# A change to a kernel

A Trainium2 kernel in Tile. Each change is traced through the code before it is run; then its result is given, and at the end why.

## The reference

~~~python
import numpy as np
import jax
import jax.numpy as jnp
def _softmax(x, axis=-1):
    return jax.nn.softmax(x, axis=axis)
def _gelu(x):
    return jax.nn.gelu(x, approximate=True)
def _silu(x):
    return jax.nn.silu(x)
def _sigmoid(x):
    return jax.nn.sigmoid(x)
def _layernorm(x, axis=-1, eps=1e-5):
    m = jnp.mean(x, axis=axis, keepdims=True)
    v = jnp.var(x, axis=axis, keepdims=True)
    return (x - m) / jnp.sqrt(v + eps)
def _scatter_add(tgt, idx, src, axis=0):
    return tgt.at[idx].add(src)
def _segment_sum(src, seg, n):
    return jax.ops.segment_sum(src, seg, n)
kernel_name = 'mk_conv_preact_d2_conv_nchw768_ffd36f'
def setup_inputs(seed: int = 0):
    np.random.seed(seed)
    _w = jnp.asarray
    def _rec_inputs():
        import jax
        import jax.numpy as jnp
        _gk = jax.random.key(seed)
        x = -0.0001538 + 1 * jax.random.normal(jax.random.fold_in(_gk, 1), (8, 768, 32, 32), jnp.float32)
        return x
    x = _rec_inputs()
    def _L0_conv_setup():
        import jax, jax.numpy as jnp
        import numpy as np
        NUM_HEADS = 12
        key = jax.random.key(seed)
        k1, k2, k3 = jax.random.split(key, 3)
        B, C, H, W = (8, 768, 32, 32)
        x = jax.random.normal(k1, (B, C, H, W), dtype=jnp.float32)
        W_qkv = jax.random.normal(k2, (3 * C, C), dtype=jnp.float32) * C ** (-0.5)
        W_proj = jax.random.normal(k3, (C, C), dtype=jnp.float32) * C ** (-0.5)
        b_proj = jnp.zeros((C,), dtype=jnp.float32)
        return {'x': x, 'W_qkv': W_qkv, 'W_proj': W_proj, 'b_proj': b_proj}
    _L0_conv_all = _L0_conv_setup()
    _L0_conv_in = {k: v for k, v in _L0_conv_all.items() if k in ('W_qkv', 'W_proj', 'b_proj', )}
    del _L0_conv_all
    def _L1_conv_setup():
        import jax, jax.numpy as jnp
        import numpy as np
        K = 7
        PAD = K // 2
        EPS = 1e-12
        def _offsets():
            offs = []
            offs += [(i, i) for i in range(K)]
            offs += [(i, K // 2) for i in range(K)]
            offs += [(i, K - 1 - i) for i in range(K)]
            offs += [(K // 2, i) for i in range(K)]
            return offs
        key = jax.random.key(seed)
        k1, k2, k3 = jax.random.split(key, 3)
        B, C, H, W = (8, 768, 64, 64)
        OUT_C = 768
        feature = jax.random.normal(k1, (B, C, H, W), dtype=jnp.float32)
        conv_w = jax.random.normal(k2, (OUT_C, C + 4 * K), dtype=jnp.float32) * 0.02
        conv_b = jax.random.normal(k3, (OUT_C,), dtype=jnp.float32) * 0.02
        return {'feature': feature, 'conv_w': conv_w, 'conv_b': conv_b}
    _L1_conv_all = _L1_conv_setup()
    _L1_conv_in = {k: v for k, v in _L1_conv_all.items() if k in ('conv_w', 'conv_b', )}
    del _L1_conv_all
    return {
        "x": x,
        "L0_conv_W_qkv": _L0_conv_in["W_qkv"],
        "L0_conv_W_proj": _L0_conv_in["W_proj"],
        "L0_conv_b_proj": _L0_conv_in["b_proj"],
        "L1_conv_conv_w": _L1_conv_in["conv_w"],
        "L1_conv_conv_b": _L1_conv_in["conv_b"],
    }
def reference(x, L0_conv_W_qkv, L0_conv_W_proj, L0_conv_b_proj, L1_conv_conv_w, L1_conv_conv_b):
    import jax
    import jax.numpy as jnp
    def _L0_conv_ref(x, W_qkv, W_proj, b_proj):
        import jax, jax.numpy as jnp
        import numpy as np
        NUM_HEADS = 12
        B, C, H, W = x.shape
        N = H * W
        nh = NUM_HEADS
        hd = C // nh
        scale = hd ** (-0.5)
        x_flat = jnp.swapaxes(x.reshape(B, C, N), 1, 2)
        qkv = x_flat @ W_qkv.T
        qkv = qkv.reshape(B, N, 3, nh, hd).transpose(2, 0, 3, 1, 4)
        q, k, v = (qkv[0], qkv[1], qkv[2])
        var_v = jnp.var(v, axis=-1, ddof=1, keepdims=True)
        var_k = jnp.var(k, axis=-1, ddof=1, keepdims=True)
        scores = var_v @ jnp.swapaxes(var_k, -2, -1) * scale
        attn = jax.nn.softmax(scores, axis=-1)
        out = attn @ v
        out = jnp.swapaxes(out, 1, 2).reshape(B, N, C)
        out = out @ W_proj.T + b_proj
        return jnp.swapaxes(out, 1, 2).reshape(B, C, H, W)
    def _L1_conv_ref(feature, conv_w, conv_b):
        import jax, jax.numpy as jnp
        import numpy as np
        K = 7
        PAD = K // 2
        EPS = 1e-12
        def _offsets():
            offs = []
            offs += [(i, i) for i in range(K)]
            offs += [(i, K // 2) for i in range(K)]
            offs += [(i, K - 1 - i) for i in range(K)]
            offs += [(K // 2, i) for i in range(K)]
            return offs
        b, c, h, w = feature.shape
        norm = jnp.sqrt(jnp.sum(feature * feature, axis=1, keepdims=True))
        feat_n = feature / jnp.maximum(norm, EPS)
        feat_pad = jnp.pad(feat_n, ((0, 0), (0, 0), (PAD, PAD), (PAD, PAD)))
        corr = jnp.stack([jnp.sum(feat_pad[:, :, r:h + r, cc:w + cc] * feat_n, axis=1) for r, cc in _offsets()], axis=1)
        x = jnp.concatenate([feature, corr], axis=1)
        out = jnp.einsum('bchw,oc->bohw', x, conv_w) + conv_b[None, :, None, None]
        return out
    def _gn(v, G=32, eps=1e-5):
        B_, C_, H_, W_ = v.shape
        g = v.reshape(B_, G, C_ // G, H_, W_)
        m = jnp.mean(g, axis=(2, 3, 4), keepdims=True)
        s = jnp.var(g, axis=(2, 3, 4), keepdims=True)
        return ((g - m) / jnp.sqrt(s + eps)).reshape(v.shape)
    def _ln_c(v, eps=1e-6):
        m = jnp.mean(v, axis=1, keepdims=True)
        s = jnp.var(v, axis=1, keepdims=True)
        return (v - m) / jnp.sqrt(s + eps)
    def _ln_t(v, eps=1e-5):
        m = jnp.mean(v, axis=-1, keepdims=True)
        s = jnp.var(v, axis=-1, keepdims=True)
        return (v - m) / jnp.sqrt(s + eps)
    def _to_tokens(v):
        B_, C_, H_, W_ = v.shape
        return v.reshape(B_, C_, H_ * W_).transpose(0, 2, 1)
    def _from_tokens(t, like):
        B_, C_, H_, W_ = like.shape
        return t.transpose(0, 2, 1).reshape(B_, C_, H_, W_)
    x = x + _L0_conv_ref(_gn(x), L0_conv_W_qkv, L0_conv_W_proj, L0_conv_b_proj)
    x = x + _L1_conv_ref(_gn(x), L1_conv_conv_w, L1_conv_conv_b)
    return x
~~~

## The kernel

This version passes the check below.

~~~python
import concourse.bass as bass
import concourse.tile as tile
from concourse import bass_isa, mybir
from concourse._compat import with_exitstack
from concourse.masks import make_identity
F32 = mybir.dt.float32
AF = mybir.ActivationFunctionType
ALU = mybir.AluOpType
AX = mybir.AxisListType
PSUM = bass.MemoryType.PSUM
DRAM = bass.MemoryType.DRAM
P = 128
NB, C, H, W = 8, 768, 32, 32
N = H * W
J = C // P
NH, HD = 12, 64
HP = NH // 2
MT = N // P
HF = N // 2
GN_EPS = 1e-5
NORM_EPS2 = 1e-24
STEP = (33, 32, 31, 1)
PAD = 99
WIN = P + PAD
ROW = PAD + N + PAD
NCORR = 28
NROW = 14
CHUNKS = 2
EX = 6
LEAD, TAIL = 12.0, 14.0
NORM_AT = 2
def windows(ap, *dims):
    return bass.AP(tensor=ap.tensor, offset=ap.offset, ap=[list(d) for d in dims])
class Later:
    def __init__(self):
        self.units, self.jobs = 0, []
    def after(self, n, job):
        self.jobs.append((self.units + n, len(self.jobs), job))
    def unit(self):
        self.units += 1
        self._run(self.units)
    def _run(self, until):
        while due := sorted((j for j in self.jobs if j[0] <= until), key=lambda j: j[:2]):
            for j in due:
                self.jobs.remove(j)
                j[2]()
    def flush(self):
        self._run(1 << 30)
@with_exitstack
def two_layers(ctx, tc, x, wkv, wproj, bproj, wconv, wcorr, bconv, out):
    nc = tc.nc
    def pool(name, bufs, **kw):
        return ctx.enter_context(tc.tile_pool(name=name, bufs=bufs, **kw))
    const = pool("const", 1)
    xnpool = pool("xnpool", 1)
    x1pool = pool("x1pool", 1)
    fpool = pool("fpool", 1)
    vopool = pool("vopool", HP)
    o0pool = pool("o0pool", 1)
    wpool = pool("wpool", 2)
    bcpool = pool("bcpool", 4)
    expool = pool("expool", EX)
    rdpool = pool("rdpool", 1)
    junkpool = pool("junkpool", 1)
    wk = pool("wk", 3)
    uvpool = pool("uvpool", 2)
    st = pool("st", 1)
    mm = pool("mm", 3, space=PSUM)
    avp = pool("avp", 2, space=PSUM)
    smp = pool("smp", 1, space=PSUM)
    dpool = pool("dpool", 4, space=DRAM)
    dconst = pool("dconst", 1, space=DRAM)
    ctx.enter_context(tc.manual_schedule())
    later = Later()
    def work(shape, name):
        return wk.tile(shape, F32, tag="wk", name=name)
    def psum(shape, name):
        return mm.tile(shape, F32, tag="mm", name=name)
    def small(name):
        return smp.tile([P, 512], F32, tag="sm", name=name)
    xv = x.rearrange("b (p j) n -> b p j n", j=J)
    ov = out.rearrange("b (p j) n -> b p j n", j=J)
    def load(pl, tag, b):
        t = pl.tile([P, J, N], F32, tag=tag, name=f"{tag}{b}")
        for j in range(J):
            nc.sync.dma_start(out=t[:, j, :], in_=xv[b, :, j, :])
        return t
    kinds = {"k": wkv[:, :, 0:C], "v": wkv[:, :, C : 2 * C], "p": wproj, "c": wconv}
    uses = ["k", "v"]
    for b in range(NB + 1):
        uses += ["c"] * (b > 0) + ["k"] * (b + 1 < NB) + ["p"] * (b < NB) + ["v"] * (b + 1 < NB)
    loaded = []
    def load_weights(engine=None):
        if len(loaded) < len(uses):
            kind = uses[len(loaded)]
            w = wpool.tile([P, J * C], F32, tag="w", name=f"w{kind}{len(loaded)}")
            src = kinds[kind]
            if kind in "kv":
                w3 = w.rearrange("p (j c) -> p j c", j=J)
                for j in range(J):
                    (engine or nc.sync).dma_start(out=w3[:, j, :], in_=src[:, j, :])
            else:
                nc.sync.dma_start(out=w.rearrange("p (a i m) -> p a i m", a=J, i=J), in_=src)
            loaded.append((kind, w))
    used = []
    def weights(kind):
        used.append(kind)
        at, w = loaded[len(used) - 1]
        assert at == kind
        return w.rearrange("p (j c) -> p j c", j=J) if kind in "kv" else w.rearrange("p (a i m) -> p a i m", a=J, i=J)
    xn = load(xnpool, "xn", 0)
    load_weights(nc.scalar)
    load_weights(nc.scalar)
    ident = const.tile([P, P], F32, name="ident")
    make_identity(nc, ident)
    group = const.tile([P, P // 4, 4], F32, name="group")
    nc.gpsimd.memset(group, 0.25)
    for base, sign in ((0, 1), (3, -1)):
        nc.gpsimd.affine_select(
            out=group, in_=group, compare_op=ALU.is_ge, fill=0.0, base=base,
            pattern=[[-4 * sign, P // 4], [0, 4]], channel_multiplier=sign,
        )
    group_m = group.rearrange("p g r -> p (g r)")
    mask = const.tile([P, 4, 3], F32, name="mask")
    nc.gpsimd.memset(mask, 1.0)
    for q in range(0, P, W):
        for line, base, cm in ((0, W - 2, -1), (2, -1, 1), (3, W - 2, -1)):
            nc.gpsimd.affine_select(
                out=mask[q : q + W, line, :], in_=mask[q : q + W, line, :], compare_op=ALU.is_ge,
                fill=0.0, base=base, pattern=[[-1, 3]], channel_multiplier=cm,
            )
    mask_m = mask.rearrange("p l j -> p (l j)")
    neghalf = const.tile([P, 4], F32, name="neghalf")
    nc.gpsimd.memset(neghalf, -0.5)
    wcorr_sb = const.tile([P, J, P], F32, name="wcorr_sb")
    nc.gpsimd.memset(wcorr_sb, 0.0)
    cs = const.tile([P, 2, HF], F32, name="cs")
    nc.gpsimd.memset(cs, 0.0)
    bproj_sb = const.tile([P, J], F32, name="bproj_sb")
    bconv_sb = const.tile([P, J], F32, name="bconv_sb")
    nc.sync.dma_start(out=bproj_sb, in_=bproj)
    nc.sync.dma_start(out=bconv_sb, in_=bconv)
    nc.sync.dma_start(out=wcorr_sb[0:NCORR, :, :], in_=wcorr)
    rows = [dconst.tile([NROW, ROW], F32, name=f"rows{i}") for i in range(2)]
    zero = work([NROW, 2 * PAD], "zero")
    nc.vector.memset(zero, 0.0)
    for r in rows:
        nc.sync.dma_start(out=r[:, 0:PAD], in_=zero[:, 0:PAD])
        nc.sync.dma_start(out=r[:, PAD + N : ROW], in_=zero[:, PAD : 2 * PAD])
    def gn_tile(name):
        return st.tile([P, 2 * J, 6], F32, tag="bn", bufs=2, name=name)
    def gn_stats(bn, t, j, hf):
        nc.vector.bn_stats(out=bn[:, 2 * j + hf, :], in_=t[:, j, hf * HF : (hf + 1) * HF])
    class Norm:
        def __init__(self, bn, name):
            self.name = name
            self.mv = st.tile([P, 2], F32, tag="mv", bufs=2, name=f"mv{name}")
            nc.vector.bn_aggr(out=self.mv, in_=bn)
        def means(self):
            name, mv = self.name, self.mv
            pm = small(f"pm{name}")
            nc.tensor.matmul(pm[:, 0:1], lhsT=group_m, rhs=mv[:, 0:1], start=True, stop=True)
            self.mean = st.tile([P, 1], F32, tag="mean", bufs=2, name=f"mean{name}")
            nc.vector.tensor_copy(self.mean, pm[:, 0:1])
            d = st.tile([P, 1], F32, tag="d", name=f"d{name}")
            nc.vector.tensor_tensor(d, mv[:, 0:1], self.mean, ALU.subtract)
            self.e = st.tile([P, 1], F32, tag="e", bufs=2, name=f"e{name}")
            nc.vector.scalar_tensor_tensor(self.e, d, d, mv[:, 1:2], ALU.mult, ALU.add)
        def spreads(self):
            name = self.name
            pv = small(f"pv{name}")
            nc.tensor.matmul(pv[:, 0:1], lhsT=group_m, rhs=self.e, start=True, stop=True)
            ve = st.tile([P, 1], F32, tag="ve", name=f"ve{name}")
            nc.vector.tensor_scalar(ve, pv[:, 0:1], GN_EPS, None, ALU.add)
            self.rstd = st.tile([P, 1], F32, tag="rstd", bufs=2, name=f"rstd{name}")
            nc.gpsimd.tensor_tensor(self.rstd, ve, neghalf[:, 0:1], ALU.pow)
        def apply(self, to, src):
            for j in range(J):
                nc.vector.tensor_scalar(to[:, j, :], src[:, j, :], self.mean, self.rstd, ALU.subtract, ALU.mult)
    def first_norm(b, xn):
        bn = gn_tile(f"bn1_{b}")
        for j in range(J):
            for hf in range(2):
                gn_stats(bn, xn, j, hf)
        norm = Norm(bn, f"a{b}")
        later.after(1, norm.means)
        later.after(2, norm.spreads)
        later.after(3, lambda: norm.apply(xn, xn))
    def head_m2(bn, m2, name):
        n = bn.shape[1]
        d = st.tile([P, 48], F32, tag="hd", name=f"hd{name}")
        s = st.tile([P, 48], F32, tag="hs", name=f"hs{name}")
        nc.vector.tensor_tensor(d[:, :n], bn[:, :, 1], bn[:, :, 4], ALU.subtract)
        nc.vector.tensor_tensor(s[:, :n], bn[:, :, 2], bn[:, :, 5], ALU.add)
        nc.vector.tensor_tensor(d[:, :n], d[:, :n], d[:, :n], ALU.mult)
        nc.vector.scalar_tensor_tensor(m2, d[:, :n], float(HD // 4), s[:, :n], ALU.mult, ALU.add)
    def to_rows(cols, dr, name):
        pt = small(f"pt{name}")
        for q in range(4):
            nc.tensor.transpose(pt[0:NH, q * P : (q + 1) * P], cols[:, q, :], ident)
        rs = work([NH, HF], f"rs{name}")
        nc.vector.tensor_copy(rs, pt[0:NH, :])
        nc.sync.dma_start(out=dr, in_=rs)
    class Keys:
        def __init__(self, b, xn):
            self.b, self.xn = b, xn
            self.km2 = st.tile([P, MT, NH], F32, tag="km2", name=f"km2_{b}")
        def group(self, n):
            t, half = n // 2, n % 2
            b = self.b
            if n == 0:
                self.w = weights("k")
            if n % 8 == 0:
                self.bn = st.tile([P, 4 * NH, 6], F32, tag="hbn", name=f"kbn{b}_{n}")
            ps = psum([P, 384], f"k{b}_{n}")
            for j in range(J):
                nc.tensor.matmul(
                    ps, lhsT=self.xn[:, j, t * P : (t + 1) * P], rhs=self.w[:, j, half * 384 : half * 384 + 384],
                    start=j == 0, stop=j == J - 1,
                )
            for h in range(HP):
                nc.vector.bn_stats(out=self.bn[:, t % 4 * NH + half * HP + h, :], in_=ps[:, h * HD : (h + 1) * HD])
            if n % 8 == 7:
                g = n // 8
                head_m2(self.bn, self.km2[:, 4 * g : 4 * g + 4, :].rearrange("p t h -> p (t h)"), f"k{b}_{g}")
            if n == 2 * MT - 1:
                load_weights()
                self.spread()
        def spread(self):
            b, km2 = self.b, self.km2
            top = st.tile([P, NH], F32, tag="top", name=f"top{b}")
            nc.vector.tensor_reduce(top, km2.rearrange("p t h -> p h t"), AX.X, ALU.max)
            most = st.tile([P, NH], F32, tag="most", name=f"most{b}")
            nc.gpsimd.partition_all_reduce(most, top, P, bass_isa.ReduceOp.max)
            self.dr = dpool.tile([NH, N], F32, tag="keys", name=f"dk{b}")
            later.after(1, lambda: self.finish(most))
        def finish(self, most):
            b = self.b
            nk = self.nk = st.tile([P, MT, NH], F32, tag="nk", bufs=2, name=f"nk{b}")
            for t in range(MT):
                nc.vector.tensor_tensor(nk[:, t, :], self.km2[:, t, :], most, ALU.subtract)
            nc.vector.tensor_scalar(nk, nk, HD ** -0.5 / (HD - 1) ** 2, None, ALU.mult)
            for g in range(2):
                later.after(1 + g, lambda g=g: to_rows(
                    nk[:, 4 * g : 4 * g + 4, :], self.dr[:, g * HF : (g + 1) * HF], f"nk{b}_{g}"
                ))
    class Values:
        def __init__(self, b, xn):
            self.b, self.xn = b, xn
            self.vt = [vopool.tile([P, MT, 2, HD], F32, tag="vo", name=f"v{b}_{hp}") for hp in range(HP)]
            self.dr = dpool.tile([NH, N], F32, tag="spread", name=f"dr{b}")
            self.m2 = st.tile([P, MT, NH], F32, tag="vm2", name=f"vm2_{b}")
        def group(self, n):
            t, half = n // 2, n % 2
            b, vt = self.b, self.vt
            if n == 0:
                self.w = weights("v")
            if n % 8 == 0:
                self.bn = st.tile([P, 4 * NH, 6], F32, tag="hbn", name=f"vbn{b}_{n}")
            ps = psum([P, 384], f"v{b}_{n}")
            for j in range(J):
                nc.tensor.matmul(
                    ps, lhsT=self.xn[:, j, t * P : (t + 1) * P], rhs=self.w[:, j, half * 384 : half * 384 + 384],
                    start=j == 0, stop=j == J - 1,
                )
            for i in range(3):
                hp = 3 * half + i
                nc.scalar.copy(vt[hp][:, t, :, :], ps[:, i * P : (i + 1) * P].rearrange("p (e d) -> p e d", e=2))
                for e in range(2):
                    nc.vector.bn_stats(out=self.bn[:, t % 4 * NH + 2 * hp + e, :], in_=vt[hp][:, t, e, :])
            if n % 8 == 7:
                g = n // 8
                m2 = self.m2[:, 4 * g : 4 * g + 4, :]
                head_m2(self.bn, m2.rearrange("p t h -> p (t h)"), f"v{b}_{g}")
                later.after(1, lambda: to_rows(m2, self.dr[:, g * HF : (g + 1) * HF], f"vm{b}_{g}"))
            if n == 2 * MT - 1:
                load_weights()
    class Pair:
        def __init__(self, b, hp, keys, values, ot):
            self.b, self.hp, self.nk, self.vt, self.m2, self.ot = b, hp, keys.nk, values.vt[hp], values.m2, ot
            self.bk, self.bc = [self.rows(r, n) for r, n in ((keys.dr, "bk"), (values.dr, "bc"))]
            self.av = avp.tile([P, 2, HF], F32, tag="av", name=f"av{b}_{hp}")
            self.sums = st.tile([P, 2, MT], F32, tag="sums", bufs=2, name=f"sums{b}_{hp}")
        def rows(self, dram, name):
            out = []
            for e in range(2):
                h = 2 * self.hp + e
                bc = bcpool.tile([P, N], F32, tag="bc", name=f"{name}{self.b}_{h}")
                nc.sync.dma_start(out=bc, in_=windows(dram[h : h + 1, :], (0, P), (1, N)))
                out.append(bc)
            return out
        def tokens(self, ts):
            b, hp = self.b, self.hp
            for t in ts:
                exs = []
                for e in range(2):
                    h = 2 * hp + e
                    ex = expool.tile([P, N], F32, tag="ex", name=f"ex{b}_{h}_{t}")
                    nc.scalar.activation(ex, self.bc[e], AF.Exp, scale=self.nk[:, t, h : h + 1])
                    exs.append(ex)
                for e in range(2):
                    h = 2 * hp + e
                    junk = junkpool.tile([P, N], mybir.dt.bfloat16, tag="junk", name=f"junk{b}_{h}_{t}")
                    nc.scalar.activation(
                        junk, self.bk[e], AF.Exp, scale=self.m2[:, t, h : h + 1], accum_out=self.sums[:, e, t : t + 1]
                    )
                for hf in range(2):
                    for e in range(2):
                        nc.tensor.matmul(
                            self.av[e * HD : (e + 1) * HD, hf, :], lhsT=self.vt[:, t, e, :],
                            rhs=exs[e][:, hf * HF : (hf + 1) * HF], start=t == 0, stop=t == MT - 1,
                        )
        def invert(self):
            self.inv = st.tile([P, 2 * MT], F32, tag="inv", bufs=2, name=f"inv{self.b}_{self.hp}")
            nc.vector.reciprocal(self.inv, self.sums.rearrange("p e t -> p (e t)"))
        def spread(self):
            b, hp = self.b, self.hp
            pt = small(f"it{b}_{hp}")
            nc.tensor.transpose(pt[0 : 2 * MT, 0:P], self.inv, ident)
            row = work([2 * MT, P], f"ir{b}_{hp}")
            nc.vector.tensor_copy(row, pt[0 : 2 * MT, 0:P])
            dr = dpool.tile([2 * MT, P], F32, tag="inv", name=f"di{b}_{hp}")
            nc.sync.dma_start(out=dr, in_=row)
            self.rd = rdpool.tile([P, N], F32, tag="rd", name=f"rd{b}_{hp}")
            for e in range(2):
                nc.sync.dma_start(
                    out=self.rd[e * HD : (e + 1) * HD, :], in_=windows(dr[e * MT : e * MT + 1, :], (0, HD), (1, N))
                )
        def finish(self):
            for hf in range(2):
                at = slice(hf * HF, (hf + 1) * HF)
                nc.vector.tensor_tensor(self.ot[:, at], self.av[:, hf, :], self.rd[:, at], ALU.mult)
    class Project:
        def __init__(self, b, ots, x1):
            self.b, self.ots, self.x1 = b, ots, x1
            self.bn = gn_tile(f"bn2_{b}")
        def group(self, n):
            hf, i = n // J, n % J
            if n == 0:
                self.w = weights("p")
            ps = psum([P, HF], f"pr{self.b}_{n}")
            for hp in range(HP):
                nc.tensor.matmul(
                    ps, lhsT=self.w[:, hp, i, :], rhs=self.ots[hp][:, hf * HF : (hf + 1) * HF],
                    start=hp == 0, stop=hp == HP - 1,
                )
            to = self.x1[:, i, hf * HF : (hf + 1) * HF]
            nc.vector.scalar_tensor_tensor(to, ps, bproj_sb[:, i : i + 1], to, ALU.add, ALU.add)
            gn_stats(self.bn, self.x1, i, hf)
            if n == 2 * J - 1:
                load_weights()
    class Corr:
        def __init__(self, b, f):
            self.b, self.f = b, f
        def gram(self, t):
            b, f = self.b, self.f
            if t % 4 == 0:
                self.dd = st.tile([P, 4, NROW - 1], F32, tag="dd", bufs=2, name=f"dd{b}_{t}")
            n = min(WIN, N - t * P)
            ps = psum([P, WIN], f"gr{b}_{t}")
            for j in range(J):
                nc.tensor.matmul(
                    ps[:, :n], lhsT=f[:, j, t * P : (t + 1) * P], rhs=f[:, j, t * P : t * P + n],
                    start=j == 0, stop=j == J - 1,
                )
            if n < WIN:
                nc.vector.memset(ps[:, n:WIN], 0.0)
            for k, o in enumerate([0] + [s * j for s in STEP for j in (1, 2, 3)]):
                sc = st.tile([P, P], F32, tag="sc", name=f"sc{b}_{t}_{k}")
                nc.vector.tensor_tensor_reduce(
                    out=sc, in0=ps[:, o : o + P], in1=ident, scale=1.0, scalar=0.0,
                    op0=ALU.mult, op1=ALU.add, accum_out=self.dd[:, t % 4, k : k + 1],
                )
            if t % 4 == 3:
                self.scale(t // 4, self.dd)
        def scale(self, hf, dd):
            b = self.b
            m = st.tile([P, 4], F32, tag="m", name=f"m{b}_{hf}")
            nc.vector.tensor_scalar(m, dd[:, :, 0], NORM_EPS2, None, ALU.max)
            rn = st.tile([P, 4], F32, tag="rn", name=f"rn{b}_{hf}")
            nc.gpsimd.tensor_tensor(rn, m, neghalf, ALU.pow)
            def columns():
                dn = st.tile([P, 4, NROW], F32, tag="dn", bufs=2, name=f"dn{b}_{hf}")
                nc.vector.tensor_copy(dn[:, :, 0], rn)
                nc.vector.tensor_tensor(dn[:, :, 13], dd[:, :, 0], rn, ALU.mult)
                for q in range(4):
                    nc.vector.scalar_tensor_tensor(
                        dn[:, q, 1:13], dd[:, q, 1:13], rn[:, q : q + 1], mask_m, ALU.mult, ALU.mult
                    )
                later.after(1, lambda: to_dram(dn))
            def to_dram(dn):
                pt = small(f"ct{b}_{hf}")
                for q in range(4):
                    nc.tensor.transpose(pt[0:NROW, q * P : (q + 1) * P], dn[:, q, :], ident)
                cr = work([NROW, HF], f"cr{b}_{hf}")
                nc.vector.tensor_copy(cr, pt[0:NROW, :])
                nc.sync.dma_start(out=rows[b % 2][:, PAD + hf * HF : PAD + (hf + 1) * HF], in_=cr)
                if hf == 1:
                    self.gather()
            later.after(1, columns)
        def gather(self, hf=0):
            b, r = self.b, rows[self.b % 2]
            at = PAD + hf * HF
            u, v = [uvpool.tile([NCORR, HF], F32, tag="uv", name=f"{n}{b}_{hf}") for n in "uv"]
            nc.sync.dma_start(out=u[0:12, :], in_=r[1:13, at : at + HF])
            nc.sync.dma_start(out=v[12:28, :], in_=windows(r[0:1, at:], (0, 16), (1, HF)))
            nc.sync.dma_start(out=u[24:28, :], in_=windows(r[13:14, at:], (0, 4), (1, HF)))
            for line, s in enumerate(STEP):
                k = 3 * line
                nc.sync.dma_start(out=v[k : k + 3, :], in_=windows(r[0:1, at + s :], (s, 3), (1, HF)))
                nc.sync.dma_start(
                    out=u[12 + k : 15 + k, :], in_=windows(r[1 + k : 2 + k, at - s :], (ROW - s, 3), (1, HF))
                )
            def product():
                nc.vector.tensor_tensor(cs[0:NCORR, hf, :], u, v, ALU.mult)
                if hf == 0:
                    self.gather(1)
            later.after(2, product)
    class Conv:
        def __init__(self, b, f, x1):
            self.b, self.f, self.x1 = b, f, x1
        def group(self, n):
            hf, i = n // J, n % J
            at = slice(hf * HF, (hf + 1) * HF)
            if n == 0:
                self.w = weights("c")
            ps = psum([P, HF], f"cv{self.b}_{n}")
            for j in range(J):
                nc.tensor.matmul(ps, lhsT=self.w[:, j, i, :], rhs=self.f[:, j, at], start=j == 0, stop=False)
            nc.tensor.matmul(ps, lhsT=wcorr_sb[:, i, :], rhs=cs[:, hf, :], start=False, stop=True)
            to = self.x1[:, i, at]
            nc.vector.scalar_tensor_tensor(to, ps, bconv_sb[:, i : i + 1], to, ALU.add, ALU.add)
            if i == J - 1:
                nc.sync.dma_start(out=ov[self.b, :, :, at], in_=self.x1[:, :, at])
            if n == 2 * J - 1:
                load_weights()
    def run(units):
        for u in units:
            u()
            later.unit()
    first_norm(0, xn)
    later.flush()
    x1 = load(x1pool, "x1", 0)
    keys = Keys(0, xn)
    run([lambda n=n: keys.group(n) for n in range(2 * MT)])
    values = Values(0, xn)
    run([lambda n=n: values.group(n) for n in range(2 * MT)])
    f = None
    for b in range(NB + 1):
        rest, mine, ots = [], [], []
        normed = b + 1 >= NB
        if b:
            corr = Corr(b - 1, f)
            rest += [(2.3, lambda t=t: corr.gram(t)) for t in range(MT)]
            conv = Conv(b - 1, f, x1)
            rest += [(6.0, lambda n=n: conv.group(n)) for n in range(2 * J)]
        if b + 1 < NB:
            xn = load(xnpool, "xn", b + 1)
            next_keys = Keys(b + 1, xn)
            for n in range(2 * MT):
                def key_unit(n=n):
                    next_keys.group(n)
                rest.append((3.9, key_unit))
        if b < NB:
            for hp in range(HP):
                if hp == 0:
                    ots.append(o0pool.tile([P, N], F32, tag="o0", name=f"o0_{b}"))
                else:
                    ots.append(values.vt[hp - 1].rearrange("p t r d -> p (t r d)"))
                for c in range(CHUNKS):
                    mine.append((hp, c))
        total = sum(w for w, _ in rest)
        lead, tail = (LEAD, TAIL) if b else (0.0, TAIL)
        done = 0.0
        def is_normed():
            nonlocal normed
            normed = True
        def others(until):
            nonlocal done
            while rest and done < until and (normed or rest[0][1].__name__ != "key_unit"):
                w, u = rest.pop(0)
                run([u])
                done += w
        others(lead)
        for k, (hp, c) in enumerate(mine):
            if c == 0:
                pair = Pair(b, hp, keys, values, ots[hp])
            per = MT // CHUNKS
            run([lambda: pair.tokens(range(c * per, (c + 1) * per))])
            if c == CHUNKS - 1:
                pair.invert()
                later.after(1, pair.spread)
                later.after(3, pair.finish)
            if not normed and k == NORM_AT:
                first_norm(b + 1, xn)
                later.after(3, is_normed)
            others(lead + (k + 1) * max(0.0, total - lead - tail) / len(mine))
        others(1e9)
        later.flush()
        if b:
            x1 = load(x1pool, "x1", b) if b < NB else None
        if b < NB:
            project = Project(b, ots, x1)
            run([lambda n=n: project.group(n) for n in range(2 * J)])
            norm = Norm(project.bn, f"b{b}")
            later.after(1, norm.means)
            later.after(2, norm.spreads)
            f = fpool.tile([P, J, N], F32, tag="f", name=f"f{b}")
            later.after(3, lambda: norm.apply(f, x1))
            if b + 1 < NB:
                keys = next_keys
                values = Values(b + 1, xn)
                run([lambda n=n: values.group(n) for n in range(2 * MT)])
            else:
                later.flush()
def kernel(**inputs):
    import numpy as _np
    import concourse.bacc as _bacc
    from concourse.bass_utils import run_bass_kernel_spmd as _run
    a = {k: _np.asarray(v) for k, v in inputs.items()}
    lines, ahead = range(4), range(1, 4)
    order = [7 * l + 3 + j for l in lines for j in ahead]
    order += [7 * l + 3 - j for l in lines for j in ahead]
    order += [7 * l + 3 for l in lines]
    w = a["L1_conv_conv_w"]
    arrays = {
        "x": a["x"].reshape(NB, C, N),
        "wkv": a["L0_conv_W_qkv"][C:].T.reshape(P, J, 2 * C),
        "wproj": a["L0_conv_W_proj"].reshape(P, J, HP, P).transpose(3, 2, 1, 0),
        "bproj": a["L0_conv_b_proj"].reshape(P, J),
        "wconv": w[:, :C].reshape(P, J, P, J).transpose(2, 3, 1, 0),
        "wcorr": w[:, C:][:, order].reshape(P, J, NCORR).transpose(2, 1, 0),
        "bconv": a["L1_conv_conv_b"].reshape(P, J),
    }
    arrays = {f"in_{k}_dram": _np.ascontiguousarray(v) for k, v in arrays.items()}
    nc = _bacc.Bacc("TRN2", target_bir_lowering=False, num_devices=1)
    args = [
        nc.dram_tensor(k, v.shape, mybir.dt.from_np(v.dtype), kind="ExternalInput").ap() for k, v in arrays.items()
    ]
    args.append(nc.dram_tensor("out_0_dram", (NB, C, N), F32, kind="ExternalOutput").ap())
    with tile.TileContext(nc) as tc:
        two_layers(tc, *args)
    r = _run(nc, [arrays], core_ids=[0])
    return r.results[0]["out_0_dram"].reshape(NB, C, H, W)
~~~

## The check

Each version is built for the chip and then run in the instruction-level simulator with its race detector on. The run must end, and the outputs must be finite and agree with the reference within bounds. A version can fail by a data race, a semaphore race, a deadlock, NaN or inf, wrong values, a read of memory that it has not written, or a refusal by the build. The simulator fills memory that was never written with NaN and refuses most reads of bytes that still belong to an earlier tile. Tile gives a tile its slot at its first write; tiles of one tag take their slots in the order in which the code first writes them, while other ready work may be reordered; a deadlock over slots is found when the kernel is built.

## Change 1, to the kernel above

~~~diff
--- before.py
+++ after.py
@@ -28,24 +28,25 @@
 CHUNKS = 2
 EX = 6
 LEAD, TAIL = 12.0, 14.0
-NORM_AT = 2
+NORM_AT = 1
 def windows(ap, *dims):
     return bass.AP(tensor=ap.tensor, offset=ap.offset, ap=[list(d) for d in dims])
 class Later:
     def __init__(self):
-        self.units, self.jobs = 0, []
-    def after(self, n, job):
-        self.jobs.append((self.units + n, len(self.jobs), job))
-    def unit(self):
-        self.units += 1
-        self._run(self.units)
-    def _run(self, until):
-        while due := sorted((j for j in self.jobs if j[0] <= until), key=lambda j: j[:2]):
-            for j in due:
-                self.jobs.remove(j)
-                j[2]()
+        self.now, self.count, self.jobs = 0.0, 0, []
+    def after(self, us, job):
+        self.count += 1
+        self.jobs.append((self.now + us, self.count, job))
+    def pass_time(self, us):
+        until = self.now + us
+        while due := [j for j in self.jobs if j[0] <= until]:
+            j = min(due, key=lambda j: j[:2])
+            self.jobs.remove(j)
+            self.now = max(self.now, j[0])
+            j[2]()
+        self.now = until
     def flush(self):
-        self._run(1 << 30)
+        self.pass_time(1e6)
 @with_exitstack
 def two_layers(ctx, tc, x, wkv, wproj, bproj, wconv, wcorr, bconv, out):
     nc = tc.nc
@@ -72,6 +73,7 @@
     dconst = pool("dconst", 1, space=DRAM)
     ctx.enter_context(tc.manual_schedule())
     later = Later()
+    ready = set()
     def work(shape, name):
         return wk.tile(shape, F32, tag="wk", name=name)
     def psum(shape, name):
@@ -183,9 +185,12 @@
             for hf in range(2):
                 gn_stats(bn, xn, j, hf)
         norm = Norm(bn, f"a{b}")
-        later.after(1, norm.means)
-        later.after(2, norm.spreads)
-        later.after(3, lambda: norm.apply(xn, xn))
+        later.after(3.0, norm.means)
+        later.after(6.0, norm.spreads)
+        def apply():
+            norm.apply(xn, xn)
+            ready.add(("xn", b))
+        later.after(8.0, apply)
     def head_m2(bn, m2, name):
         n = bn.shape[1]
         d = st.tile([P, 48], F32, tag="hd", name=f"hd{name}")
@@ -233,7 +238,7 @@
             most = st.tile([P, NH], F32, tag="most", name=f"most{b}")
             nc.gpsimd.partition_all_reduce(most, top, P, bass_isa.ReduceOp.max)
             self.dr = dpool.tile([NH, N], F32, tag="keys", name=f"dk{b}")
-            later.after(1, lambda: self.finish(most))
+            later.after(3.0, lambda: self.finish(most))
         def finish(self, most):
             b = self.b
             nk = self.nk = st.tile([P, MT, NH], F32, tag="nk", bufs=2, name=f"nk{b}")
@@ -241,7 +246,7 @@
                 nc.vector.tensor_tensor(nk[:, t, :], self.km2[:, t, :], most, ALU.subtract)
             nc.vector.tensor_scalar(nk, nk, HD ** -0.5 / (HD - 1) ** 2, None, ALU.mult)
             for g in range(2):
-                later.after(1 + g, lambda g=g: to_rows(
+                later.after(3.0 + 2 * g, lambda g=g: to_rows(
                     nk[:, 4 * g : 4 * g + 4, :], self.dr[:, g * HF : (g + 1) * HF], f"nk{b}_{g}"
                 ))
     class Values:
@@ -272,7 +277,10 @@
                 g = n // 8
                 m2 = self.m2[:, 4 * g : 4 * g + 4, :]
                 head_m2(self.bn, m2.rearrange("p t h -> p (t h)"), f"v{b}_{g}")
-                later.after(1, lambda: to_rows(m2, self.dr[:, g * HF : (g + 1) * HF], f"vm{b}_{g}"))
+                def rows():
+                    to_rows(m2, self.dr[:, g * HF : (g + 1) * HF], f"vm{b}_{g}")
+                    ready.add(("values", b, g))
+                later.after(4.0, rows)
             if n == 2 * MT - 1:
                 load_weights()
     class Pair:
@@ -387,7 +395,7 @@
                     nc.vector.scalar_tensor_tensor(
                         dn[:, q, 1:13], dd[:, q, 1:13], rn[:, q : q + 1], mask_m, ALU.mult, ALU.mult
                     )
-                later.after(1, lambda: to_dram(dn))
+                later.after(3.0, lambda: to_dram(dn))
             def to_dram(dn):
                 pt = small(f"ct{b}_{hf}")
                 for q in range(4):
@@ -397,7 +405,7 @@
                 nc.sync.dma_start(out=rows[b % 2][:, PAD + hf * HF : PAD + (hf + 1) * HF], in_=cr)
                 if hf == 1:
                     self.gather()
-            later.after(1, columns)
+            later.after(2.5, columns)
         def gather(self, hf=0):
             b, r = self.b, rows[self.b % 2]
             at = PAD + hf * HF
@@ -413,9 +421,10 @@
                 )
             def product():
                 nc.vector.tensor_tensor(cs[0:NCORR, hf, :], u, v, ALU.mult)
+                ready.add(("cs", b, hf))
                 if hf == 0:
                     self.gather(1)
-            later.after(2, product)
+            later.after(6.0, product)
     class Conv:
         def __init__(self, b, f, x1):
             self.b, self.f, self.x1 = b, f, x1
@@ -434,83 +443,82 @@
                 nc.sync.dma_start(out=ov[self.b, :, :, at], in_=self.x1[:, :, at])
             if n == 2 * J - 1:
                 load_weights()
-    def run(units):
+    def run(us, units):
         for u in units:
             u()
-            later.unit()
+            later.pass_time(us)
     first_norm(0, xn)
     later.flush()
     x1 = load(x1pool, "x1", 0)
     keys = Keys(0, xn)
-    run([lambda n=n: keys.group(n) for n in range(2 * MT)])
+    run(3.9, [lambda n=n: keys.group(n) for n in range(2 * MT)])
     values = Values(0, xn)
-    run([lambda n=n: values.group(n) for n in range(2 * MT)])
+    run(3.9, [lambda n=n: values.group(n) for n in range(2 * MT)])
     f = None
     for b in range(NB + 1):
-        rest, mine, ots = [], [], []
-        normed = b + 1 >= NB
+        rest, runs, ots = [], [], []
         if b:
             corr = Corr(b - 1, f)
-            rest += [(2.3, lambda t=t: corr.gram(t)) for t in range(MT)]
+            rest += [(2.3, None, lambda t=t: corr.gram(t)) for t in range(MT)]
             conv = Conv(b - 1, f, x1)
-            rest += [(6.0, lambda n=n: conv.group(n)) for n in range(2 * J)]
+            rest += [(6.0, ("cs", b - 1, n // J), lambda n=n: conv.group(n)) for n in range(2 * J)]
         if b + 1 < NB:
             xn = load(xnpool, "xn", b + 1)
             next_keys = Keys(b + 1, xn)
-            for n in range(2 * MT):
-                def key_unit(n=n):
-                    next_keys.group(n)
-                rest.append((3.9, key_unit))
+            rest += [(3.9, ("xn", b + 1), lambda n=n: next_keys.group(n)) for n in range(2 * MT)]
         if b < NB:
             for hp in range(HP):
                 if hp == 0:
                     ots.append(o0pool.tile([P, N], F32, tag="o0", name=f"o0_{b}"))
                 else:
                     ots.append(values.vt[hp - 1].rearrange("p t r d -> p (t r d)"))
-                for c in range(CHUNKS):
-                    mine.append((hp, c))
-        total = sum(w for w, _ in rest)
-        lead, tail = (LEAD, TAIL) if b else (0.0, TAIL)
+                runs += [(hp, c) for c in range(CHUNKS)]
+        total = sum(r[0] for r in rest)
+        lead = LEAD if b else 0.0
         done = 0.0
-        def is_normed():
-            nonlocal normed
-            normed = True
         def others(until):
             nonlocal done
-            while rest and done < until and (normed or rest[0][1].__name__ != "key_unit"):
-                w, u = rest.pop(0)
-                run([u])
-                done += w
+            while rest and done < until:
+                n = next((n for n, r in enumerate(rest) if r[1] is None or r[1] in ready), None)
+                if n is None:
+                    return
+                us, _, unit = rest.pop(n)
+                run(us, [unit])
+                done += us
         others(lead)
-        for k, (hp, c) in enumerate(mine):
+        while runs and ("values", b, 1) not in ready:
+            later.pass_time(1.0)
+        for k, (hp, c) in enumerate(runs):
             if c == 0:
                 pair = Pair(b, hp, keys, values, ots[hp])
             per = MT // CHUNKS
-            run([lambda: pair.tokens(range(c * per, (c + 1) * per))])
+            run(0.93 * 2 * per, [lambda: pair.tokens(range(c * per, (c + 1) * per))])
             if c == CHUNKS - 1:
                 pair.invert()
-                later.after(1, pair.spread)
-                later.after(3, pair.finish)
-            if not normed and k == NORM_AT:
+                later.after(3.0, pair.spread)
+                later.after(9.0, pair.finish)
+            if k == NORM_AT and b + 1 < NB:
                 first_norm(b + 1, xn)
-                later.after(3, is_normed)
-            others(lead + (k + 1) * max(0.0, total - lead - tail) / len(mine))
-        others(1e9)
+            others(lead + (k + 1) * max(0.0, total - lead - TAIL) / len(runs))
+        while rest:
+            others(1e9)
+            if rest:
+                later.pass_time(1.0)
         later.flush()
         if b:
             x1 = load(x1pool, "x1", b) if b < NB else None
         if b < NB:
             project = Project(b, ots, x1)
-            run([lambda n=n: project.group(n) for n in range(2 * J)])
+            run(5.2, [lambda n=n: project.group(n) for n in range(2 * J)])
             norm = Norm(project.bn, f"b{b}")
-            later.after(1, norm.means)
-            later.after(2, norm.spreads)
+            later.after(3.0, norm.means)
+            later.after(6.0, norm.spreads)
             f = fpool.tile([P, J, N], F32, tag="f", name=f"f{b}")
-            later.after(3, lambda: norm.apply(f, x1))
+            later.after(8.0, lambda: norm.apply(f, x1))
             if b + 1 < NB:
                 keys = next_keys
                 values = Values(b + 1, xn)
-                run([lambda n=n: values.group(n) for n in range(2 * MT)])
+                run(3.9, [lambda n=n: values.group(n) for n in range(2 * MT)])
             else:
                 later.flush()
 def kernel(**inputs):
~~~

### Trace

1. Hunks in order.
- `NORM_AT` 2→1. `Later` counts microseconds: `after(us, job)`, `pass_time(us)`, `flush` = `pass_time(1e6)`.
- New set `ready`.
- `first_norm`: jobs at 3, 6 and 8 us; `apply` adds `("xn", b)`. Touches `xn` and tags `mv`, `mean`, `rstd`, `sm`.
- `Keys`: `finish` at +3, `to_rows` at +3 and +5. Touches `nk`, `wk`, `sm`.
- `Values`: local `rows()` at +4, adds `("values", b, g)`.
- `Corr`: `columns` +2.5, `to_dram` +3, `product` +6, which adds `("cs", b, hf)`. Touches `dd`, `rn`, `dn`, `uv`, `cs`.
- Main loop: `run(us, units)`; `rest` entries are (us, key, unit); `others` takes the first ready entry; a wait for values; `pair.finish` at +9; a drain loop; new delays on the second norm.

No shape, index, bank or DMA size changes. What can break is the order in which the code issues instructions, under `tc.manual_schedule()`.

2. Does the new `Later` lose or misorder jobs? `pass_time` picks `min(due, key=lambda j: j[:2])`, sets `self.now` to the job's time, then calls it, so a nested `after` counts from that time. The list is recomputed each trip, so nested jobs that are due run too. `self.count` makes ties unique, so functions are never compared. No job calls `pass_time`. After a flush `now` grows by 1e6; nine or so flushes stay near 1e7, where doubles resolve 0.1 us easily. Sound.

3. Names. `apply` closes over the parameters `b`, `xn` and the local `norm`. `rows` in `Values.group` is local to that method, which never uses the outer list `rows`; `Corr` still sees the list. Its `m2`, `g`, `b` are fixed per call. Every call of `run` printed has the new first argument, and no use of `normed`, `mine` or `is_normed` remains. `lambda: norm.apply(f, x1)` binds late, but runs 8 us into the 62.4 us `Values` run, or in the final `later.flush()`, before `f`, `norm` or `x1` is rebound.

4. Can `others` take key units before conv units and trip `assert at == kind`? `uses` wants c before k for b≥1. Take b = 1..6: total = 18.4 + 72 + 62.4 = 152.8; share per run (152.8−12−14)/12 = 10.57. `others(12)` issues six grams (11.5 < 12, ending at 13.8). After k=0, the bound is 22.57: grams 7 and 8, done 18.4; conv lacks cs and keys lack xn, so it returns.
Let gram 8 be issued at 0. `columns` is at 2.5, `to_dram` 5.5, `product(0)` 11.5, `product(1)` 17.5. The k=1 tokens take 0.93·2·4 = 7.44 us, from 2.3 to 9.74; there `first_norm` is issued, so xn is ready at 17.74. The k=2 tokens end at 17.18: cs half 0 is ready, xn is not. Conv 0 is taken, so weights go c first. At 23.18 all keys are ready, and list order puts convs 1..11 ahead of keys.
Conv therefore also finishes before the keys, and `load_weights` keeps order p then v with two `wpool` slots. Order holds.

5. b=0: only keys in `rest`, lead 0, share 48.4/12 = 4.03. xn 1 is normalised at k=1; its `apply` comes 8 us later, during k=3. `others` at k=1 and k=2 finds nothing ready; at k=3 it catches up. `weights("k")` is the third use and the third load. b=7: no keys, `b + 1 < NB` stops `first_norm`. b=8: `runs` is empty, so the values wait is skipped; the drain loop passes 1 us at a time until cs is ready. Each key in `ready` has an issued producer, so neither Python loop is endless.

6. Is every read issued after its write? Key units read `xn` only after `apply`. Conv n reads `cs[:, hf, :]` under `("cs", b - 1, n // J)`, added after the multiply. `Pair` reads `values.dr`: half 0 is queued at group 7 and done by group 9; half 1 is forced by `("values", b, 1) not ready`. `keys.nk` is written within the 3.9 us after the last key group; `keys.dr`: for b=0 it finishes inside the Values run, later ones at the flush before `project`. `f` is applied before the next grams. No read precedes its write.

7. Do delayed jobs hold a slot past the next first write of its tag, which could deadlock? `av` has 2: pair hp's `finish` is 9 us after its `invert`; pair hp+1's two chunks alone take 14.88 us, so it is issued before pair hp+2's first matmul. `rd` has 1: pair hp+1's `spread` comes at least 17.88 us after pair hp's `invert`, past the 9. `sums` and `inv` have 2: read at once and at +3. The last pair is flushed before `Project`.

8. Single-slot corr tiles: `rn` and `m` of half 0 are written at gram 3; `columns` reads at +2.5, and gram 7 rewrites four units later, +9.2 or more. `dd` and `dn` have 2. `uv` has 2: `gather(1)` is called after the multiply that reads the old pair. `cs` halves of the next batch are written after all convs of this one. `sm` and `wk` tiles live inside one job each.

9. Larger tiles. `xn` b+1 is loaded after all Values(b) groups were issued; `first_norm` rewrites it in place before any key reads it. `x1` reloads after the drain and flush, so conv and its output DMA are issued. `vo` tiles of b+1 are written after `Project` has read `ots`. `pair.finish` of hp writes `vt[hp-1]`, whose lhsT reads by pair hp−1 are issued earlier. `hbn` is used by Keys and Values in turn, never interleaved. `km2` is rewritten at a group 7, long after `finish`.

10. Queues. The delayed values rows now go to the sync queue behind the next `xn` load, which waits on matmuls already issued. The `bc` loads wait on activations already issued. All waits point back in issue order, so no cycle forms across queues. Tile generates the semaphores from these accesses; no manual one is added. The DRAM windows into `rows` come after both `to_dram` writes, and the two buffers still alternate by batch.

11. Arithmetic: the same instructions with the same operands, so values stay. The riskiest new access is conv's read of `cs`, since `others` may pick out of order; `r[1] is None or r[1] in ready` closes it, with step 4's timing keeping c before k, by 17.18 against 17.74. That margin is thin but fixed at build time, as the clock is a Python count. The forecast is a pass.

Verdict before the run: it passes the check (chance of passing: 90 in 100).

### Result

The version passed the check. It also gave the right result on a Trainium2 chip.

## Why change 1 passed

A near version produced NaN or inf:

~~~text
NonfiniteError: dr0_468 has 65536 nan elements, 50%
~~~

From that version to this one:

~~~diff
--- before.py
+++ after.py
@@ -278,5 +278,8 @@
                 m2 = self.m2[:, 4 * g : 4 * g + 4, :]
                 head_m2(self.bn, m2.rearrange("p t h -> p (t h)"), f"v{b}_{g}")
-                later.after(4.0, lambda: to_rows(m2, self.dr[:, g * HF : (g + 1) * HF], f"vm{b}_{g}"))
+                def rows():
+                    to_rows(m2, self.dr[:, g * HF : (g + 1) * HF], f"vm{b}_{g}")
+                    ready.add(("values", b, g))
+                later.after(4.0, rows)
             if n == 2 * MT - 1:
                 load_weights()
@@ -484,4 +487,6 @@
                 done += us
         others(lead)
+        while runs and ("values", b, 1) not in ready:
+            later.pass_time(1.0)
         for k, (hp, c) in enumerate(runs):
             if c == 0:
~~~

The change could most easily break where `Pair.rows` broadcasts `values.dr` at b=0. `run(3.9, ...)` passes 3.9 after the last `values.group(15)`, but its `to_rows` is due at `later.after(4.0, rows)`, 0.1 later. At b=0 `lead` is 0.0, so `done < until` is false at once and `others(lead)` passes no time.

In this version `while runs and ("values", b, 1) not in ready:` calls `later.pass_time(1.0)`, so the second half of `dr0` is written in code order before the first `Pair` reads it. For batches 1 to 7 the lead grams already pass that time.

The near version lacks that loop and the `ready.add(("values", b, g))`. Its message fits: one broadcast row is 128 × 1024 = 131072 elements, and the unwritten half is 128 × 512 = 65536, 50%. Columns 512 to 1023 of `dr0` had no writer issued yet, so the read returned the NaN fill. The starting kernel had `later.after(1, ...)` with `later.unit()` after each group, so the job ran at once.

The rule, from the code and the message: a dependency exists only on a write that the code has already issued.

The trace in hindsight. Step 6 decided it: it names the `dr` half and the `("values", b, 1) not ready` loop, though not the 3.9 against 4.0 gap that makes the loop necessary at b=0.

Step 11 is false in "by 17.18 against 17.74. That margin is thin". `("cs", b - 1, 0)` is added at 11.5 and `("xn", b + 1)` at 17.74, a lead of 6.24; 17.18 is merely when `others` looks, and list order picks conv even if both are ready. Step 2's "nine or so flushes" is eleven.

The pass settles the doubts over slots and weight order in the simulator; the chip run gave the right result.

To carry over. When deferred jobs change from a unit count to a time delay, compare each delay with the time the code passes before the first read, above all on the first trip with no filler work; a read issued before its write gets no dependency.
